# A change to a kernel

A Trainium2 kernel in raw Bass. Each change is traced through the code before it is run; then its result is given, and at the end why.

## The inputs

From the reference program:

~~~python
kernel_name = 'mk_gnn_resnorm_d2_gnn_r8_46cb7a'
~~~

The reference program's inputs, by name, type and shape:

~~~text
x: float32 [6250, 256]
src: int32 [106250]
dst: int32 [106250]
L0_gnn_hyperedge_attr: float32 [1250, 256]
L0_gnn_W: float32 [256, 256]
L0_gnn_att: float32 [1, 8, 64]
L1_gnn_W_gc: float32 [256, 256]
L1_gnn_b_gc: float32 [256]
L1_gnn_W_res: float32 [256, 256]
L1_gnn_b_res: float32 [256]
L1_gnn_Wg: float32 [256, 64]
L1_gnn_bg: float32 [64]
L1_gnn_w1: float32 [64, 256, 512]
L1_gnn_b1: float32 [64, 512]
L1_gnn_w2: float32 [64, 512, 256]
L1_gnn_b2: float32 [64, 256]
L1_gnn_gamma: float32 [256]
L1_gnn_beta: float32 [256]
~~~

## The kernel

This version passes the check below. Parts that the changes do not touch are left out, as marked.

~~~python
from contextlib import ExitStack
import concourse.bass as bass
from concourse import mybir
F32 = mybir.dt.float32
F16 = mybir.dt.float16
BF16 = mybir.dt.bfloat16
I32 = mybir.dt.int32
I16 = mybir.dt.int16
ALU = mybir.AluOpType
ACT = mybir.ActivationFunctionType
X = mybir.AxisListType.X
P = 128
NODES, FEAT = 6250, 256
NTILE = -(-NODES // P)
LAST = NODES - (NTILE - 1) * P
EDGES = 106250
# ... lines 17 to 21 left out
PAIR = 2 * P
NT = -(-2 * (EDGES // PAIR + NTILE) // 16) * 16
NTM = 4 * P
HEADS, CH = 8, 32
HYPER = 1250
# ... lines 27 to 32 left out
MT = (2 * NODES) // P + EXPERTS
ZCOLS = 7 * FEAT
assert MT % 7 == 0 and NT // 2 <= NTM
# ... lines 36 to 40 left out
assert 0 < EREST < P and P * NT < 2 * MIDDLE + 2048
# ... lines 42 to 67 left out
class EdgeScatter:
# ... lines 69 to 71 left out
    def on(self, pool):
        self.pool, self.bound = pool, pool.to_reg(P * NT - 1)
        return self
    def columns(self, first, last):
        for c in range(first, last):
# ... lines 77 to 79 left out
            self.pool.indirect_dma_start(self.table[:, :], bass.IndirectOffsetOnAxis(ap=self.slot[:, c:c + 1], axis=0),
                                         self.pay[:, c, :], None, bounds_check=self.bound,
# ... lines 82 to 90 left out
def phase_rank(nc, k):
    with ExitStack() as ctx:
        sb = lambda n, s, d: ctx.enter_context(nc.sbuf_tensor(n, s, d))
        ps = lambda n, s, d: ctx.enter_context(nc.psum_tensor(n, s, d))
        sem = k.sem
        key = sb("key", [P, 2, ECOL], I32)
        keyi = sb("keyi", [P, 2, ECOL], I32)
# ... lines 98 to 106 left out
        offi = sb("offi", [NTILE, ECOL], I32)
# ... lines 108 to 111 left out
        tilesi = sb("tilesi", [P, NTILE], I32)
# ... lines 113 to 118 left out
        tabi = sb("tabi", [P, 3, 4], I32)
        fill = sb("fill", [P, NT, 2], F32)
# ... lines 121 to 131 left out
        s_T = sem("column_totals_summed")
# ... lines 133 to 144 left out
        eqa = k.big1[:, :, :].rearrange("p i n -> p (i n)").bitcast(F16)[:, 0:EQA * ECOL].rearrange("p (b t) -> p b t", b=EQA)
        eq = [eqa[:, b, :] if b < EQA else eqb[:, b - EQA, :] for b in range(NTILE)]
        @block.sync
        def _(sp):
# ... lines 149 to 155 left out
            for j in range(3):
                sp.dma_start(k.tab[j, :].rearrange("(p t) -> p t", p=P), tabi[:, j, :]).then_inc(s_out, 16)
# ... lines 158 to 187 left out
        def _(act):
            act.wait_ge(s_const, 8)
            act.activation(upper16[:, :], k.upper[:, :], ACT.Copy).then_inc(s_u16, 1)
        @block.tensor
        def _(pe):
            pe.wait_ge(s_const, 8)
            pe.wait_ge(s_u16, 1)
            for j in range(2):
# ... lines 196 to 200 left out
                last.then_inc(s_T, 1)
# ... lines 202 to 217 left out
        def _(dve):
# ... lines 219 to 221 left out
            for j in range(2):
                o(dve.tensor_scalar(keyi[:, 1, :], key[:, j, :], 7, None, ALU.arith_shift_right))
                o(dve.tensor_copy(bucket[:, :], keyi[:, 1, :]))
                for b in range(NTILE):
                    dve.tensor_scalar(eq[b], bucket[:, :], float(b), None, ALU.is_equal).then_inc(s_eq, 1)
# ... lines 227 to 234 left out
                dve.wait_ge(s_T, j + 1)
# ... lines 236 to 269 left out
                o(dve.scalar_tensor_tensor(slot[:, :], keyi[:, 0, :], float(NT), keyi[:, 1, :], ALU.mult, ALU.add))
# ... lines 271 to 274 left out
                o(dve.tensor_tensor(cmp[:, :, :], ends[:, :].unsqueeze(1).to_broadcast([P, 4, NTILE]),
                                    tnum[:, :].unsqueeze(2).to_broadcast([P, 4, NTILE]), ALU.is_le))
# ... lines 277 to 282 left out
def phase_place(nc, k):
    with ExitStack() as ctx:
        sb = lambda n, s, d: ctx.enter_context(nc.sbuf_tensor(n, s, d))
# ... lines 286 to 295 left out
        oht = sb("onehot_tile", [P, RING, NT], F16)
# ... lines 297 to 300 left out
        HNT = NT // 2
# ... lines 302 to 307 left out
        s_mm = sem("projected")
        s_cp = sem("projection_copied")
        s_oh = sem("place_onehots_ready")
# ... lines 311 to 315 left out
        idle = k.idle
        block = ctx.enter_context(nc.Block())
        @block.sync
        def _(sp):
# ... lines 320 to 322 left out
            with sp.Fori(0, NTILE // 2) as i:
# ... lines 324 to 328 left out
            for c in range(HCH):
                t = NTILE + c
                rows = min(P, HYPER - c * P)
                sp.wait_ge(s_xfree, t + 1)
                sp.dma_start(xin[0:rows, t % 2, :], k.attr[c * P:c * P + rows, :]).then_inc(s_x[t % 2], 16)
                if rows < P:
                    sp.dma_start(xin[rows:rows + 1, t % 2, :], k.attr[HYPER - 1:HYPER, :]).then_inc(s_x[t % 2], 16)
# ... lines 336 to 344 left out
        def _(act):
            act.sem_inc(s_xfree, 2)
            act.sem_inc(s_cp, 2)
            def project(t, u, dst):
                act.wait_ge(s_tr, t + 1)
                act.activation(xT[:, u, :, :], pT[:, u, :, :], ACT.Copy).then_inc(s_xT, 1)
                act.wait_ge(s_mm, t + 1)
                act.sem_inc(idle["act"], 1)
                act.activation(dst, pX[:, u, 0:FEAT], ACT.Copy).then_inc(s_cp, 1)
            row = lambda t: k.big1[:, bass.ds(t, 1), :].rearrange("p a n -> p (a n)")
            with act.Fori(0, NTILE // 2) as i:
# ... lines 356 to 361 left out
            act.activation(bTs[:, 0:BANK], pC[0:HEADS, :], ACT.Copy, scale=-1.0).then_inc(s_bTs, 1)
            act.activation(bTs[:, BANK:2 * BANK], pX[0:HEADS, 0, :], ACT.Copy, scale=-1.0).then_inc(s_bTs, 1)
            act.activation(bTs[:, 2 * BANK:HCH * P], pX[0:HEADS, 1, 0:2 * P], ACT.Copy, scale=-1.0).then_inc(s_bTs, 1)
        @block.tensor
        def _(pe):
# ... lines 367 to 373 left out
            def place(n, r):
                pe.wait_ge(s_oh, n * 3 + 3)
# ... lines 376 to 381 left out
            def transpose(u, loaded):
                pe.wait_ge(s_x[u], loaded)
# ... lines 384 to 387 left out
            def project(t, u):
# ... lines 389 to 394 left out
                last.then_inc(s_mm, 1)
            with pe.Fori(0, NTILE // 2) as i:
# ... lines 397 to 416 left out
        def _(dve):
# ... lines 418 to 421 left out
            with dve.Fori(0, PLACED // RING) as i:
                for r in range(RING):
# ... lines 424 to 426 left out
                    at = lambda q: k.place[:, q, bass.ds(n, 1)]
                    e = k.pay1[:, bass.ds(n, 1), :].rearrange("p a b -> p (a b)")
                    for q in range(2):
                        dve.tensor_scalar(ohp[:, r, q, :], k.iota16[:, 0:P], at(0), e[:, q:q + 1], ALU.is_equal, ALU.mult).then_inc(s_oh, 1)
                    dve.tensor_scalar(oht[:, r, :], k.iota16[:, 0:NT], at(1), None, ALU.is_equal).then_inc(s_oh, 1)
            dve.wait_ge(s_w, 32)
            def logits(dst, rows, n, half):
                w = attb[:, :, half * CH:(half + 1) * CH].unsqueeze(1).to_broadcast([P, n, HEADS, CH])
                pv = prod[:, 0:n * FEAT].rearrange("p (i h c) -> p i h c", h=HEADS, c=CH)
                o(dve.tensor_tensor(pv, rows.rearrange("p i (h c) -> p i h c", c=CH), w, ALU.mult))
                o(dve.tensor_reduce(dst, pv, X, ALU.add))
            for r in range(NTILE // 7):
                dve.wait_ge(s_cp, 7 * r + 9)
                logits(k.a[:, 7 * r:7 * r + 7, :], k.big1[:, 7 * r:7 * r + 7, :], 7, 0)
# ... lines 441 to 447 left out
def phase_count(nc, k):
    with ExitStack() as ctx:
        sb = lambda n, s, d: ctx.enter_context(nc.sbuf_tensor(n, s, d))
        sem = k.sem
        Q, U = 4, 4
        edges = sb("edges", [P, NT, 2], F32)
        tab = sb("tabrow", [1, NTM], I32)
# ... lines 455 to 460 left out
        fill = sb("fillD", [P, NT, 2], F32)
        run = ctx.enter_context(nc.psum_tensor("running", [P, 3 * BANK], F32))
        s_in, loaded = k.inputs(32)
# ... lines 464 to 466 left out
        s_oh = sem("onehots_ready")
        s_mm = sem("counted")
# ... lines 469 to 477 left out
        idle = k.idle
        block = ctx.enter_context(nc.Block())
        @block.sync
        def _(sp):
            sp.dma_start(edges[:, :, :], k.SS.rearrange("(p t) c -> p t c", p=P)).then_inc(s_in, 16)
            sp.dma_start(tab[:, :], k.tab[0:1, :]).then_inc(s_in, 16)
            sp.wait_ge(s_z, 7)
            sp.dma_start(k.DS.rearrange("(p t) c -> p t c", p=P), fill[:, :, :]).then_inc(s_fill, 16)
            sp.wait_ge(s_in, loaded)
            sp.wait_ge(s_ed, 1)
            sp.dma_start(k.SS.rearrange("(p t) c -> p t c", p=P), edges[:, :, :]).then_inc(s_tot, 16)
            with sp.Fori(0, NT // Q) as i:
                for q in range(Q // 2):
                    bucket = sp.value_load(tab[0:1, bass.ds(i * (Q // 2) + q, 1)], min_val=0, max_val=NTILE)
# ... lines 492 to 514 left out
        def _(dve):
# ... lines 516 to 522 left out
            dve.wait_ge(s_in, loaded)
            dve.tensor_tensor(edges[:, :, :], edges[:, :, :], k.placed[:, :, :], ALU.add).then_inc(s_ed, 1)
            dve.wait_ge(s_ed, 1)
            with dve.Fori(0, NT // (U * Q)) as i:
                for u in range(U):
# ... lines 528 to 530 left out
                    for q in range(Q):
                        e = edges[:, bass.ds(n * Q + q, 1), :].rearrange("p a b -> p (a b)")
                        dve.tensor_scalar(ohn[:, u, q, :], k.iota16[:, 0:P], e[:, 0:1], None, ALU.is_equal).then_inc(s_oh, 1)
                        dve.tensor_scalar(ohe[:, u, q, :], k.iota16[:, :], e[:, 1:2], None, ALU.is_equal).then_inc(s_oh, 1)
        @block.tensor
        def _(pe):
# ... lines 537 to 539 left out
            last.then_inc(s_mm, 1)
            pe.wait_ge(s_mm, 1)
            pe.sem_inc(s_used, U)
            with pe.Fori(0, NT // (U * Q)) as i:
                for u in range(U):
                    n = i * U + u
                    for q in range(Q):
                        pe.wait_ge(s_oh, n * (2 * Q) + 2 * q + 2)
# ... lines 548 to 553 left out
                        last.then_inc(s_mm, 1)
                    pe.wait_ge(s_mm, n * Q + Q + 1)
                    pe.sem_inc(s_used, 1)
        @block.scalar
        def _(act):
            act.sem_inc(s_evac, 1)
            act.wait_ge(s_z, 7)
            act.wait_ge(s_in, loaded)
            def snapshot(b, u):
                ends = act.value_load(k.ends[0:1, bass.ds(b, 1)], min_val=1, max_val=NT)
                act.wait_ge(s_mm, ends + 1)
# ... lines 565 to 567 left out
                act.activation(snap[:, u, :], run[:, 0:HC], ACT.Copy, accum_out=k.degrun[:, bass.ds(b, 1)]).then_inc(s_snap, 1)
# ... lines 569 to 584 left out
            with act.Fori(1, NTILE // 2) as i:
# ... lines 586 to 600 left out
def phase_softmax(nc, k):
    with ExitStack() as ctx:
        sb = lambda n, s, d: ctx.enter_context(nc.sbuf_tensor(n, s, d))
# ... lines 604 to 636 left out
        idle = k.idle
# ... lines 638 to 640 left out
        def _(sp):
# ... lines 642 to 648 left out
            with sp.Fori(0, NTILE // 2 - 1) as i:
# ... lines 650 to 658 left out
        def _(dve):
# ... lines 660 to 678 left out
            def scale(i, u, g):
# ... lines 680 to 682 left out
                dve.tensor_tensor(xs[:, hs, :], row(k.big1, i)[:, g * HALF * CH:(g + 1) * HALF * CH].rearrange("p (h c) -> p h c", c=CH),
                                  rs[:, u, hs].unsqueeze(2).to_broadcast([P, HALF, CH]), ALU.mult).then_inc(s_xs, 1)
            def half(i, u, g, before, loaded):
# ... lines 686 to 693 left out
                if g == 0:
                    dve.wait_ge(s_lc[u], loaded)
# ... lines 696 to 705 left out
            def bucket(i, u, loaded):
                half(i, u, 0, True, loaded)
# ... lines 708 to 710 left out
            with dve.Fori(0, NTILE // 2) as i:
# ... lines 712 to 716 left out
            wide = dinv[:, :].unsqueeze(2).to_broadcast([P, NTILE, HEADS])
# ... lines 718 to 727 left out
        def _(act):
# ... lines 729 to 732 left out
            def split(i, u):
                act.activation(ai[:, u, :], row(a2, i), ACT.Copy).then_inc(s_ai, 1)
# ... lines 735 to 748 left out
            def keep(i, u):
                act.wait_ge(s_xs, i * 2 + 2)
                act.sem_inc(idle["act"], 1)
                act.activation(row(nt, i), ntop[:, u, :], ACT.Copy)
                act.activation(row(k.rD, i), rs[:, u, :], ACT.Copy).then_inc(s_kept, 1)
            def half(i, u, g, before, more):
                def ahead(j):
                    if g == 0:
                        lower(i, u, HALF + j, i * HEADS + j + 1)
                    elif more:
# ... lines 759 to 763 left out
                if g == 0 and more:
# ... lines 765 to 775 left out
            def bucket(i, u, before, more):
                half(i, u, 0, before, more)
                half(i, u, 1, before, more)
            split(0, 0)
            for h in range(HALF):
                lower(0, 0, h, None)
            bucket(0, 0, False, True)
            with act.Fori(0, NTILE // 2 - 1) as i:
                bucket(i * 2 + 1, 1, True, True)
                bucket(i * 2 + 2, 0, True, True)
            bucket(NTILE - 2, 1, True, True)
            bucket(NTILE - 1, 0, True, False)
            keep(NTILE - 1, 0)
        @block.tensor
        def _(pe):
            pe.wait_ge(s_z, 2)
            for g in range(2):
                for c, w in banks(0, HC):
                    last = pe.matmul(OE[:, g, c:c + w], Pb[:, 0, 0:P], Pb[:, 0, c:c + w], start=True, stop=True)
            last.then_inc(s_pm, 1)
            pe.wait_ge(s_pm, 1)
            pe.sem_inc(s_pm, 1)
            with pe.Fori(0, NTILE) as i:
                for g in range(2):
                    pe.wait_ge(s_xs, i * 2 + g + 1)
                    pe.sem_inc(idle["pe"], 1)
                    for c, w in banks(0, HYPER):
                        for j in range(HALF):
                            h = g * HALF + j
                            last = pe.matmul(OE[CH * j:CH * j + CH, g, c:c + w], xs[:, h, :], Pb[:, h, c:c + w],
                                             start=False, stop=True, skip_group_check=True)
                    last.then_inc(s_pm, 1)
def phase_messages_back(nc, k):
    with ExitStack() as ctx:
        sb = lambda n, s, d: ctx.enter_context(nc.sbuf_tensor(n, s, d))
        ps = lambda n, s, d: ctx.enter_context(nc.psum_tensor(n, s, d))
        sem = k.sem
        Q, B = 4, 4
        NI = NT // Q
        ROW = FEAT + HEADS
        Rl = sb("R_last", [P, HYPER], F32)
        binv = sb("binv", [P, HYPER], F32)
# ... lines 818 to 824 stand in the diff
        rest = sb("u_rest", [P, NTILE, 2 * HEADS], F32)
        uq = sb("uq", [P, 2, Q // 2, 3, 2 * HEADS], BF16)
        rows = sb("rowsS", [P, B, Q, ROW], F32)
        z = sb("zS", [P, Q, HEADS], F32)
        low = sb("lowS", [P, Q, HEADS], F32)
        w = sb("wS", [P, 2, Q, HEADS], F32)
        pO = ps("pO", [P, 2, Q, P], F32)
        pU = ps("pU", [P, 2, BANK], F32)
        pm = ps("pmS", [P, 2 * (Q // 2), BANK], F32)
        s_in, loaded = k.inputs(48)
        s_bc = sem("column_sums")
        s_sc = sem("oe_scaled")
        s_tp = sem("oe_transposed")
        s_oe = sem("oe_ready")
        s_tb = sem("hyperedge_rows_stored")
        s_z = sem("messages_zeroed")
        s_u3 = sem("u_parts_ready")
        s_idx = sem("source_idx_ready")
        s_oh = sem("source_oh_ready")
        s_g = [sem("hyperedge_rows_gathered%d" % b) for b in range(B)]
        s_T = sem("oh_transposed")
        s_Tc = sem("oh_transposes_copied")
        s_uq = sem("bucket_u_copied")
        s_U = sem("edge_u_summed")
        s_arg = sem("edge_exponents_ready")
        s_e = sem("edge_exps_ready")
        s_mul = sem("rows_weighted")
        s_mm = sem("messages_summed")
        s_add = sem("messages_kept")
        idle = k.idle
        block = ctx.enter_context(nc.Block())
        @block.sync
        def _(sp):
            sp.dma_start(Rl[:, :], k.total[:, 0:HYPER]).then_inc(s_in, 16)
            sp.dma_start(edges[:, :, :], k.SS.rearrange("(p t) c -> p t c", p=P)).then_inc(s_in, 16)
            sp.dma_start(tab[:, :], k.tab[2:3, :]).then_inc(s_in, 16)
            sp.wait_ge(s_oe, HCH // 2 + 1)
            sp.dma_start(k.OEB.rearrange("(c p) n -> p c n", p=P), oeb[:, :, :]).then_inc(s_tb, 16)
        @block.gpsimd
# ... lines 864 to 877 stand in the diff
            for c, n in banks(0, HYPER):
                last = pe.matmul(pm[:, c // BANK, 0:n], k.ones[:, :], Rl[:, c:c + n], start=True, stop=True)
            last.then_inc(s_bc, 1)
            pe.wait_ge(s_sc, 1)
            for r in range(HCH // 2):
                if r >= 2:
                    pe.wait_ge(s_oe, r)
                for c in range(2):
                    for g in range(2):
                        last = pe.transpose(pO[:, r % 2, 2 * c + g, :], k.oeT[:, g, (2 * r + c) * P:(2 * r + c + 1) * P],
                                            k.ident[:, :])
                last.then_inc(s_tp, 1)
            pe.wait_ge(s_oe, HCH // 2 + 1)
            def transpose(n, u):
                pe.wait_ge(s_oh, n + 1)
                pe.wait_ge(s_Tc, n + 1)
                pe.sem_inc(idle["pe"], 1)
                for q in range(Q):
                    last = pe.transpose(pO[:, u % 2, q, :], oh[:, u % B, q, :], k.ident[:, :])
                last.then_inc(s_T, 1)
            def edge_u(n, u):
                pe.wait_ge(s_Tc, n + 3)
                pe.wait_ge(s_uq, n * (Q // 2) + Q // 2)
                pe.wait_ge(s_arg, n + 1)
                pe.sem_inc(idle["pe"], 1)
                for q in range(Q):
                    for part in range(3):
                        last = pe.matmul(pU[:, u % 2, q * 2 * HEADS:(q + 1) * 2 * HEADS], ohT[:, u % 2, q, :],
                                         uq[:, u % 2, q // 2, part, :], start=(part == 0), stop=(part == 2))
                last.then_inc(s_U, 1)
            def sums(n, u):
                pe.wait_ge(s_mul, n + 1)
                pe.sem_inc(idle["pe"], 1)
                for q in range(Q):
                    g = q // 2
                    if q % 2 == 0:
                        pe.wait_ge(s_add, n * (Q // 2) + g + 1)
                        pe.sem_inc(idle["pe"], 1)
                    last = pe.matmul(pm[:, (u % 2) * (Q // 2) + g, 0:FEAT], oh[:, u % B, q, :], rows[:, u % B, q, 0:FEAT],
                                     start=(q % 2 == 0), stop=(q % 2 == 1))
                    if q % 2:
                        last.then_inc(s_mm, 1)
            transpose(0, 0)
            transpose(1, 1)
            edge_u(0, 0)
            def step(n, u, left):
                if left > 1:
                    edge_u(n + 1, u + 1)
                if left > 2:
                    transpose(n + 2, u + 2)
                sums(n, u)
            with pe.Fori(0, NI // B - 1) as i:
                for u in range(B):
                    step(i * B + u, u, B)
            for u in range(B):
                step(NI - B + u, u, B - u)
        @block.scalar
        def _(act):
            act.wait_ge(s_in, loaded)
            for r in range(HCH // 2):
                act.wait_ge(s_tp, r + 1)
                act.activation(oeb[:, 2 * r:2 * r + 2, 0:FEAT], pO[:, r % 2, :, :].rearrange("p (c g) n -> p c (g n)", c=2),
# ... lines 940 to 963 stand in the diff
                    copy(n + 2, u + 2)
            with act.Fori(0, NI // B - 1) as i:
                for u in range(B):
                    step(i * B + u, u, B)
            for u in range(B):
                step(NI - B + u, u, B - u)
        @block.vector
        def _(dve):
            o = k.order.on(dve)
            dve.sem_inc(s_U, 2)
            dve.sem_inc(s_arg, 2)
            dve.sem_inc(s_add, Q)
            o(dve.tensor_copy(u3[:, :, 0, :], k.u[:, :, :]))
            o(dve.tensor_tensor(rest[:, :, :], k.u[:, :, :], u3[:, :, 0, :], ALU.subtract))
            o(dve.tensor_copy(u3[:, :, 1, :], rest[:, :, :]))
            o(dve.tensor_tensor(rest[:, :, :], rest[:, :, :], u3[:, :, 1, :], ALU.subtract))
# ... lines 980 to 985 stand in the diff
            o(dve.reciprocal(binv[:, :], binv[:, :]))
            o(dve.tensor_tensor(k.oeT[:, :, 0:HYPER], k.oeT[:, :, 0:HYPER],
                                binv[:, :].unsqueeze(1).to_broadcast([P, 2, HYPER]), ALU.mult))
# ... lines 989 to 1001 stand in the diff
                dve.wait_ge(s_U, n + 3)
                dve.wait_ge(s_g[u % B], gathered)
                dve.sem_inc(idle["dve"], 1)
                o(dve.scalar_tensor_tensor(low[:, :, :], b, 0.2, uu[:, :, HEADS:], ALU.mult, ALU.add))
                o(dve.tensor_tensor(z[:, :, :], b, uu[:, :, 0:HEADS], ALU.add))
                o(dve.tensor_tensor(z[:, :, :], z[:, :, :], low[:, :, :], ALU.max))
                dve.tensor_scalar(z[:, :, :], z[:, :, :], 0.0, None, ALU.min).then_inc(s_arg, 1)
            def weigh(n, u):
# ... lines 1010 to 1043 stand in the diff
                                k.rD[:, :, :].unsqueeze(3).to_broadcast([P, NTILE, HEADS, CH]), ALU.mult))
def phase_first_norm(nc, k):
    with ExitStack() as ctx:
        sb = lambda n, s, d: ctx.enter_context(nc.sbuf_tensor(n, s, d))
        sem = k.sem
        K = 7
        xc = sb("xc", [P, 2, K, FEAT], F32)
        sq = sb("sq", [P, 2, K, FEAT], F32)
        mean = sb("mean", [P, NTILE], F32)
        var = sb("var", [P, NTILE], F32)
        dsq = sb("dsq", [P, NTILE], F32)
        s_x = [sem("xc_loaded0"), sem("xc_loaded1")]
        s_z = sem("xc_zeroed")
        s_used = sem("xc_used")
        s_v = sem("variance_ready")
        s_sd = sem("deviation_ready")
        s_h = sem("h_ready")
        s_st = [sem("h_stored0"), sem("h_stored1")]
        block = ctx.enter_context(nc.Block())
        @block.sync
        def _(sp):
            for r in range(NTILE // K):
                u = r % 2
                if r < 2:
                    sp.wait_ge(s_z, 1)
                else:
                    sp.wait_ge(s_used, r - 1)
                full = K if r < NTILE // K - 1 else K - 1
                sp.dma_start(xc[:, u, 0:full, :], k.x[r * K * P:(r * K + full) * P, :].rearrange("(i p) n -> p i n", p=P)).then_inc(s_x[u], 16)
                if full < K:
                    sp.dma_start(xc[0:LAST, u, full, :], k.x[(NTILE - 1) * P:NODES, :]).then_inc(s_x[u], 16)
            for r in range(NTILE // K):
                sp.wait_ge(s_h, r + 1)
                sp.dma_start(k.H[r * K * P:(r + 1) * K * P, :].rearrange("(i p) n -> p i n", p=P), sq[:, r % 2, :, :]).then_inc(s_st[r % 2], 16)
            sp.wait_ge(s_st[0], 64)
            sp.wait_ge(s_st[1], 48)
        @block.scalar
        def _(act):
            act.wait_ge(s_v, 1)
# ... lines 1083 to 1085 left out
        def _(dve):
# ... lines 1087 to 1089 left out
            bc = lambda t, r: t[:, r * K:(r + 1) * K].unsqueeze(2).to_broadcast([P, K, FEAT])
            for r in range(NTILE // K):
                y = k.big1[:, r * K:(r + 1) * K, :]
# ... lines 1093 to 1106 left out
            for r in range(NTILE // K):
                y = k.big1[:, r * K:(r + 1) * K, :]
# ... lines 1109 to 1112 left out
def phase_gather(nc, k):
    with ExitStack() as ctx:
        sb = lambda n, s, d: ctx.enter_context(nc.sbuf_tensor(n, s, d))
        ps = lambda n, s, d: ctx.enter_context(nc.psum_tensor(n, s, d))
        sem = k.sem
        Q, B = 4, 4
        edges = sb("edgesT", [P, NT, 2], F32)
        tab = sb("tabrowT", [1, NTM], I32)
        idx = sb("idx", [P, NT], I32)
        oh = sb("ohT", [P, B, Q, P], F32)
        rows = sb("rows", [P, B, Q, FEAT + 1], F32)
# ... lines 1124 to 1127 left out
        s_in, loaded = k.inputs(32)
        s_m0 = sem("m_zeroed")
        s_idx = sem("idx_ready")
        s_oh = sem("oh_ready")
        s_g = [sem("rows_gathered%d" % b) for b in range(B)]
        s_mm = sem("rows_summed")
        s_add = sem("m_added")
        idle = k.idle
        block = ctx.enter_context(nc.Block())
        NI = NT // Q
        @block.sync
        def _(sp):
            sp.dma_start(edges[:, :, :], k.DS.rearrange("(p t) c -> p t c", p=P)).then_inc(s_in, 16)
            sp.dma_start(tab[:, :], k.tab[1:2, :]).then_inc(s_in, 16)
# ... lines 1142 to 1147 left out
        def _(pool):
            bound = pool.to_reg(NTILE * P - 1)
            pool.wait_ge(s_idx, 1)
            for n in range(NI):
                if n >= B:
                    pool.wait_ge(s_mm, (n - B) * (Q // 2) + Q // 2)
                for q in range(Q):
                    pool.indirect_dma_start(rows[:, n % B, q, 0:FEAT], None, k.H[:, :],
                                            bass.IndirectOffsetOnAxis(ap=idx[:, n * Q + q:n * Q + q + 1], axis=0),
                                            bounds_check=bound).then_inc(s_g[n % B], 16)
        @block.tensor
        def _(pe):
            with pe.Fori(0, NI // B) as i:
                for u in range(B):
                    n = i * B + u
                    pe.wait_ge(s_oh, n + 1)
                    pe.wait_ge(s_g[u], i * (16 * Q) + 16 * Q)
                    pe.sem_inc(idle["pe"], 1)
                    for q in range(Q):
# ... lines 1167 to 1170 left out
                        last = pe.matmul(pm[:, (u % 2) * (Q // 2) + g, 0:FEAT + 1], oh[:, u, q, :], rows[:, u, q, :],
                                         start=(q % 2 == 0), stop=(q % 2 == 1))
                        if q % 2:
                            last.then_inc(s_mm, 1)
        @block.vector
        def _(dve):
            dve.sem_inc(s_add, Q)
            dve.memset(rows[:, :, :, FEAT:], 1.0).then_inc(s_m0, 1)
            dve.memset(zero[:, :], 0.0).then_inc(s_z, 1)
            dve.wait_ge(s_in, loaded)
            dve.tensor_copy(idx[:, :], edges[:, :, 1]).then_inc(s_idx, 1)
            dve.memset(k.big2[:, :, :], 0.0).then_inc(s_m0, 1)
            dve.wait_ge(s_m0, 2)
            def prepare(n, u):
                dve.tensor_tensor(oh[:, u, :, :], k.iota[:, :].unsqueeze(1).to_broadcast([P, Q, P]),
                                  edges[:, bass.ds(n * Q, Q), 0:1].to_broadcast([P, Q, P]), ALU.is_equal).then_inc(s_oh, 1)
            def add(n, u, more):
                to = [dve.value_load(tab[0:1, bass.ds(n * (Q // 2) + g, 1)], min_val=0, max_val=NTILE - 1) for g in range(Q // 2)]
                dve.wait_ge(s_mm, n * (Q // 2) + Q // 2)
                dve.sem_inc(idle["dve"], 1)
                if more:
                    prepare(n + B, u)
                for g in range(Q // 2):
                    m = k.big2[:, bass.ds(to[g], 1), :].rearrange("p a n -> p (a n)")
                    dve.wait_ge(s_add, n * (Q // 2) + g + Q)
                    dve.tensor_tensor(m, m, pm[:, (u % 2) * (Q // 2) + g, 0:FEAT + 1], ALU.add).then_inc(s_add, 1)
            for u in range(B):
                prepare(u, u)
            with dve.Fori(0, NI // B - 1) as i:
                for u in range(B):
                    add(i * B + u, u, True)
            for u in range(B):
                add(NI - B + u, u, False)
def phase_route(nc, k):
    with ExitStack() as ctx:
        sb = lambda n, s, d: ctx.enter_context(nc.sbuf_tensor(n, s, d))
# ... lines 1207 to 1228 left out
        e3i = sb("e3i", [P, E], I32)
# ... lines 1230 to 1232 left out
        t2i = sb("t2i", [P, 2], I32)
# ... lines 1234 to 1238 left out
        s_w, loaded = k.inputs(96)
# ... lines 1240 to 1245 left out
        s_mm = sem("x3_summed")
# ... lines 1247 to 1259 left out
        idle = k.idle
        block = ctx.enter_context(nc.Block())
        def tiles(eng, body):
            with eng.Fori(0, NTILE // 2) as i:
# ... lines 1264 to 1266 left out
        def skewed(eng, step):
            step(-2, 0, 1, 0, 0)
            step(-1, 1, 1, 1, 0)
            with eng.Fori(0, NTILE // 2 - 1) as i:
                for u in range(2):
                    step(i * 2 + u, u, 1, 1, 1)
            step(NTILE - 3, 0, 1, 1, 1)
            step(NTILE - 2, 1, 0, 1, 1)
            step(NTILE - 1, 0, 0, 0, 1)
# ... lines 1276 to 1287 left out
        def _(pool):
# ... lines 1289 to 1292 left out
            def body(t, u):
                pool.wait_ge(s_tr, t + 1)
                pool.sem_inc(idle["pool"], 1)
                pool.tensor_copy(st[:, u, 2:4, :].rearrange("p c n -> p (c n)"),
                                 k.big1[:, bass.ds(t, 1), :].rearrange("p a n -> p (a n)")).then_inc(s_x, 1)
            tiles(pool, body)
        @block.tensor
        def _(pe):
            pe.wait_ge(s_w, loaded)
            pe.sem_inc(s_tr, 2)
            pe.sem_inc(s_mm, 2)
# ... lines 1304 to 1318 left out
            def multiply(t, u):
# ... lines 1320 to 1324 left out
                last.then_inc(s_mm, 1)
# ... lines 1326 to 1332 left out
            def step(t, u, one, two, three):
                if one:
                    transpose(t + 2, u)
                if three:
                    transpose3(t, u)
                if two:
                    multiply(t + 1, 1 - u)
                if three:
                    logits(t, u)
            skewed(pe, step)
# ... lines 1343 to 1350 left out
        def _(act):
# ... lines 1352 to 1356 left out
            def copy(t, u):
                act.wait_ge(s_mm, t + 1)
                act.wait_ge(s_tr, t + 3)
                act.sem_inc(idle["act"], 1)
                act.activation(sT[:, u, :, :], pT[:, u, :, :], ACT.Copy).then_inc(s_sT, 1)
            def copy3(t, u):
                act.wait_ge(s_tr3, t + 1)
                act.sem_inc(idle["act"], 1)
                act.activation(x3T[:, u, :, :].rearrange("p c n -> p (c n)"), p3[:, u, 0:2 * P], ACT.Copy).then_inc(s_x3T, 1)
            def keep(t, u):
                act.wait_ge(s_x3, t + 3)
                act.sem_inc(idle["act"], 1)
                act.activation(k.big2[:, bass.ds(t, 1), 0:FEAT].rearrange("p a n -> p (a n)"), x3[:, u, :],
                               ACT.Copy).then_inc(s_keep, 1)
            def step(t, u, one, two, three):
                if one:
                    copy(t + 2, u)
                if three:
                    copy3(t, u)
                if two:
                    keep(t + 1, 1 - u)
            skewed(act, step)
# ... lines 1379 to 1381 left out
        def _(dve):
# ... lines 1383 to 1389 left out
            dve.wait_ge(s_w, loaded)
# ... lines 1391 to 1397 left out
            def add(t, u):
                dve.wait_ge(s_mm, t + 3)
                dve.wait_ge(s_keep, t + 1)
                dve.sem_inc(idle["dve"], 1)
                dve.tensor_tensor(x3[:, u, :], pX[:, u, 0:FEAT], bias[:, 0, :], ALU.add).then_inc(s_x3, 1)
# ... lines 1403 to 1407 left out
            def step(t, u, one, two, three):
                if one and (isinstance(t, int) is False or t < NTILE - 3):
                    stage(t + 3, 1 - u)
                if two:
                    add(t + 1, 1 - u)
                if three:
                    logits(t, u)
            stage(0, 0)
            skewed(dve, step)
            dve.wait_ge(s_L, NTILE + 2)
            dve.wait_ge(s_cst, 2)
            wide = lambda t: t.unsqueeze(2).to_broadcast([P, NTILE, E])
            num = k.iota[:, 0:E].unsqueeze(1).to_broadcast([P, NTILE, E])
            for j in range(2):
# ... lines 1422 to 1425 left out
                o(dve.tensor_tensor(A[j][:, :, :], num, wide(first[:, :]), ALU.is_equal))
# ... lines 1427 to 1450 left out
            o(dve.tensor_tensor(cmp2[:, :, :], e3[:, 1, :].unsqueeze(1).to_broadcast([P, 2, E]),
                                tn2[:, :].unsqueeze(2).to_broadcast([P, 2, E]), ALU.is_le))
# ... lines 1453 to 1461 left out
            o(dve.tensor_tensor(rank[:, :, :], rank[:, :, :], e3[:, 2, :].unsqueeze(1).to_broadcast([P, NTILE, E]), ALU.add))
# ... lines 1463 to 1470 left out
def phase_dispatch(nc, k):
    with ExitStack() as ctx:
        sb = lambda n, s, d: ctx.enter_context(nc.sbuf_tensor(n, s, d))
        sem = k.sem
        idx = sb("didx", [P, 2, 2], I32)
        rows = sb("drows", [P, 2, FEAT], F32)
        s_st = sem("rows_staged")
        s_sc = [sem("rows_scattered0"), sem("rows_scattered1")]
        idle = k.idle
        block = ctx.enter_context(nc.Block())
        @block.scalar
        def _(act):
            def stage(t, u, used):
# ... lines 1484 to 1486 left out
                act.activation(idx[:, u, :], k.sidx[:, bass.ds(t, 1), :].rearrange("p a n -> p (a n)"), ACT.Copy).then_inc(s_st, 1)
                act.activation(rows[:, u, :], k.big2[:, bass.ds(t, 1), 0:FEAT].rearrange("p a n -> p (a n)"), ACT.Copy).then_inc(s_st, 1)
            for u in range(2):
                stage(u, u, None)
            with act.Fori(1, NTILE // 2) as i:
# ... lines 1492 to 1495 left out
        def _(pool):
            bound = pool.to_reg(MT * P - 1)
            def scatter(t, u):
                pool.wait_ge(s_st, t * 2 + 2)
                pool.sem_inc(idle["pool"], 1)
                for j in range(2):
                    pool.indirect_dma_start(k.xbuf[:, :], bass.IndirectOffsetOnAxis(ap=idx[:, u, j:j + 1], axis=0),
                                            rows[:, u, :], None, bounds_check=bound, oob_is_err=False).then_inc(s_sc[u], 16)
            with pool.Fori(0, NTILE // 2) as i:
# ... lines 1505 to 1509 left out
def phase_experts(nc, k):
    with ExitStack() as ctx:
        sb = lambda n, s, d: ctx.enter_context(nc.sbuf_tensor(n, s, d))
# ... lines 1513 to 1515 left out
        B = 4
        tab = sb("etab", [1, 2 * P], I32)
# ... lines 1518 to 1529 left out
        s_in, loaded = k.inputs(32)
# ... lines 1531 to 1536 left out
        s_g = sem("gelu_ready")
# ... lines 1538 to 1541 left out
        idle = k.idle
        block = ctx.enter_context(nc.Block())
        def tiles(eng, body):
            with eng.Fori(0, MT // B) as i:
# ... lines 1546 to 1549 left out
        def _(sp):
            sp.dma_start(tab[:, :], k.etab[:, :]).then_inc(s_in, 16)
            sp.dma_start(b1r[:, :], k.b1[:, :]).then_inc(s_in, 16)
            sp.wait_ge(s_in, loaded)
            def load(t, u, i):
                e = sp.value_load(tab[0:1, bass.ds(t, 1)], min_val=0, max_val=EXPERTS - 1)
# ... lines 1556 to 1563 left out
        def _(pe):
            pe.wait_ge(s_in, loaded)
# ... lines 1566 to 1572 left out
            def hidden(t, w, loaded):
                u = w % 2
                pe.wait_ge(s_ld[w], loaded)
# ... lines 1576 to 1581 left out
                pe.wait_ge(s_g, t + 1)
# ... lines 1583 to 1588 left out
            def outputs(t, w):
# ... lines 1590 to 1593 left out
                pe.wait_ge(s_g, t + 3)
# ... lines 1595 to 1599 left out
            with pe.Fori(0, MT // B) as i:
# ... lines 1601 to 1605 left out
        def _(act):
            act.wait_ge(s_in, loaded)
            act.sem_inc(s_g, 2)
            act.wait_ge(s_b, 1)
            def body(t, u, i):
                e = act.value_load(tab[0:1, bass.ds(t, 1)], min_val=0, max_val=EXPERTS - 1)
# ... lines 1612 to 1616 left out
                last.then_inc(s_g, 1)
            tiles(act, body)
        @block.vector
        def _(dve):
# ... lines 1621 to 1624 left out
            def rows(t, u):
# ... lines 1626 to 1632 left out
            rows(0, 0)
            with dve.Fori(0, MT // B) as i:
                for u in range(B):
                    rows(i * B + u + 1, u + 1)
# ... lines 1637 to 1639 left out
        def _(pool):
# ... lines 1641 to 1647 left out
            with pool.Fori(0, MT // 2) as i:
# ... lines 1649 to 1651 left out
def phase_combine(nc, k):
    with ExitStack() as ctx:
        sb = lambda n, s, d: ctx.enter_context(nc.sbuf_tensor(n, s, d))
        sem = k.sem
        idx = sb("cidx", [P, 2, 2], I32)
        rows = sb("crows", [P, 2, 2, FEAT], F32)
        s_idx = sem("cidx_ready")
        s_g = [sem("y_gathered0"), sem("y_gathered1")]
        s_add = sem("y_added")
        idle = k.idle
        block = ctx.enter_context(nc.Block())
        @block.gpsimd
        def _(pool):
            bound = pool.to_reg(MT * P - 1)
            def gather(t, u):
                pool.wait_ge(s_idx, t + 1)
                pool.sem_inc(idle["pool"], 1)
                for j in range(2):
                    pool.indirect_dma_start(rows[:, u, j, :], None, k.ybuf[:, :],
                                            bass.IndirectOffsetOnAxis(ap=idx[:, u, j:j + 1], axis=0),
                                            bounds_check=bound).then_inc(s_g[u], 16)
            with pool.Fori(0, NTILE // 2) as i:
# ... lines 1674 to 1677 left out
        def _(dve):
            def prepare(t, u):
                dve.tensor_copy(idx[:, u, :], k.gidx[:, bass.ds(t, 1), :].rearrange("p a n -> p (a n)")).then_inc(s_idx, 1)
            def add(t, u, i):
                y = k.big2[:, bass.ds(t, 1), 0:FEAT].rearrange("p a n -> p (a n)")
                dve.wait_ge(s_g[u], i * 32 + 32)
                dve.sem_inc(idle["dve"], 1)
                for j in range(2):
                    dve.scalar_tensor_tensor(y, rows[:, u, j, :], k.gate[:, j, bass.ds(t, 1)], y, ALU.mult, ALU.add).then_inc(s_add, 1)
                    dve.wait_ge(s_add, t * 2 + j + 1)
                    dve.sem_inc(idle["dve"], 1)
            for u in range(2):
                prepare(u, u)
            with dve.Fori(0, NTILE // 2 - 1) as i:
                for u in range(2):
                    add(i * 2 + u, u, i)
                    prepare(i * 2 + u + 2, u)
            add(NTILE - 3, 0, NTILE // 2 - 1)
            prepare(NTILE - 1, 0)
            add(NTILE - 2, 1, NTILE // 2 - 1)
            add(NTILE - 1, 0, NTILE // 2)
def phase_last_norm(nc, k):
    with ExitStack() as ctx:
        sb = lambda n, s, d: ctx.enter_context(nc.sbuf_tensor(n, s, d))
# ... lines 1702 to 1716 left out
        s_in, loaded = k.inputs(32)
# ... lines 1718 to 1730 left out
        idle = k.idle
        block = ctx.enter_context(nc.Block())
        @block.sync
        def _(sp):
            sp.dma_start(gb[:, 0, :], k.gamma.partition_broadcast(P)).then_inc(s_in, 16)
            sp.dma_start(gb[:, 1, :], k.beta.partition_broadcast(P)).then_inc(s_in, 16)
            for r in range(NR):
                sp.wait_ge(s_o, r + 1)
                full = K if r < NR - 1 else K - 1
                sp.dma_start(k.out[r * K * P:(r * K + full) * P, :].rearrange("(i p) n -> p i n", p=P),
                             k.big1[:, r * K:r * K + full, :]).then_inc(s_out, 16)
            sp.dma_start(k.out[(NTILE - 1) * P:NODES, :], k.big1[0:LAST, NTILE - 1, :]).then_inc(s_out, 16)
            sp.wait_ge(s_out, stored)
        @block.gpsimd
        def _(pool):
            pool.affine_select(out=mask[:, :], in_=k.ones[:, 0:1], compare_op=ALU.is_ge, fill=0.0,
                               base=LAST - 1, pattern=[[0, 1]], channel_multiplier=-1).then_inc(s_mask, 1)
            pool.wait_ge(s_in, loaded)
            pool.tensor_tensor(k.big1[:, :, :], k.big1[:, :, :], gb[:, 1, :].unsqueeze(1).to_broadcast([P, NTILE, FEAT]),
# ... lines 1750 to 1756 left out
        def _(act):
# ... lines 1758 to 1765 left out
            with act.Fori(0, NR) as r:
# ... lines 1767 to 1769 left out
                for c in range(K):
                    t = bass.ds(r * K + c, 1)
                    last = act.activation(sq[:, 0, c, :], k.big1[:, t, :].rearrange("p a n -> p (a n)"), ACT.Square,
# ... lines 1773 to 1777 left out
        def _(dve):
# ... lines 1779 to 1781 left out
            dve.wait_ge(s_in, loaded)
# ... lines 1783 to 1787 left out
            o(dve.tensor_tensor(y, y, mean[:, :].unsqueeze(1).to_broadcast([P, NTILE, FEAT]), ALU.subtract))
# ... lines 1789 to 1803 left out
            o(dve.tensor_tensor(y, y, scale[:, :].unsqueeze(1).to_broadcast([P, NTILE, FEAT]), ALU.mult))
            dve.wait_ge(s_xb, 1)
            tile = lambda m, r, c: m[:, bass.ds(r * K + c, 1), 0:FEAT].rearrange("p a n -> p (a n)")
            with dve.Fori(0, NR) as r:
                o.enter(r, 2)
                for c in range(K):
                    last = dve.scalar_tensor_tensor(tile(k.big1, r, c), tile(k.big2, r, c), 1.0, tile(k.big1, r, c), ALU.mult, ALU.add,
# ... lines 1811 to 1821 left out
            with dve.Fori(0, NR) as r:
                for c in range(K):
                    t = bass.ds(r * K + c, 1)
                    last = dve.tensor_scalar(tile(k.big1, r, c), tile(k.big1, r, c), mu[:, t], var[:, t], ALU.add, ALU.mult)
# ... lines 1826 to 1828 left out
def gnn_resnorm_kernel(nc, x, src, dst, attr, W, att, W_gc, b_gc, W_res, b_res, Wg, bg, w1, b1, w2, b2, gamma, beta, out):
    with ExitStack() as ctx:
# ... lines 1831 to 1839 left out
        k.idle = {e: k.sem("idle_" + e) for e in ("pool", "act", "pe", "sp", "dve")}
# ... lines 1841 to 1844 left out
        sb = lambda n, s, d: ctx.enter_context(nc.sbuf_tensor(n, s, d))
        k.SS = k.dram("slots_by_source", (P * NT, 2), F32)
        k.DS = k.dram("slots_by_target", (P * NT, 2), F32)
        k.tab = k.dram("tile_tables", (3, NTM), I32)
        k.LC = k.dram("negative_log_counts", (NTILE, P, HC), F32)
        k.total = k.dram("total_counts", (P, HC), F32)
        k.OEB = k.dram("hyperedge_rows", (HCH * P, FEAT + HEADS), F32)
# ... lines 1852 to 1854 left out
        k.etab = k.dram("expert_of_tile", (1, 2 * P), I32)
# ... lines 1856 to 1862 left out
        k.ends = sb("ends_int", [P, NTILE], I32)
# ... lines 1864 to 1866 left out
        k.big1 = sb("big1", [P, NTILE, FEAT], F32)
        lasting, k.sem = k.sem, early_sem
        sort = ExitStack()
        with sort:
            k.oeT = sort.enter_context(nc.sbuf_tensor("oeT", [P, 2, HCH * P], F32))
            with ExitStack() as edges:
                eb = lambda n, s, d: edges.enter_context(nc.sbuf_tensor(n, s, d))
                k.iota16 = eb("iota16", [P, HC], F16)
                k.degrun = eb("running_degree", [P, NTILE], F32)
                k.slotD = eb("target_slot", [P, ECOL], I32)
                k.pay = eb("pay", [P, 2, ECOL, 2], F32)
                k.targets = EdgeScatter(k.DS, k.slotD, k.pay[:, 1, :, :], [k.sem("target_edges_scattered0"), k.sem("target_edges_scattered1")])
                with ExitStack() as sources:
                    ub = lambda n, s, d: sources.enter_context(nc.sbuf_tensor(n, s, d))
                    k.slotS = ub("source_slot", [P, ECOL], I32)
                    k.pay1 = ub("pay_plus_one", [P, PLACED, 2], F32)
                    k.place = ub("place", [P, 2, PLACED], F32)
                    k.placed = ub("placed", [P, NT, 2], F32)
# ... lines 1885 to 1918 left out
~~~

## The check

Each version is built for the chip and then run in the instruction-level simulator with its race detector on. The run must end, and the outputs must be finite and agree with the reference within bounds. A version can fail by a data race, a semaphore race, a deadlock, NaN or inf, wrong values, a read of memory that it has not written, or a refusal by the build. The simulator fills memory that was never written with NaN and refuses most reads of bytes that still belong to an earlier tile.

## Change 1, to the kernel above

~~~diff
--- before.py
+++ after.py
@@ -818,7 +818,7 @@
         oeb = sb("oeb", [P, HCH, ROW], F32)
         edges = sb("edgesS", [P, NT, 2], F32)
         tab = sb("tabrowS", [1, NTM], I32)
-        idx = sb("idxS", [P, B, Q], I32)
+        idx = sb("idxS", [P, NT], I32)
         oh = sb("ohS", [P, B, Q, P], F32)
         ohT = sb("ohTS", [P, 2, Q, P], BF16)
         u3 = sb("u3", [P, NTILE, 3, 2 * HEADS], BF16)
@@ -864,14 +864,14 @@
         def _(pool):
             bound = pool.to_reg(HCH * P - 1)
             pool.wait_ge(s_tb, 16)
-            with pool.Fori(0, NI // B) as i:
-                for u in range(B):
-                    pool.wait_ge(s_idx, i * B + u + 1)
-                    pool.sem_inc(idle["pool"], 1)
-                    for q in range(Q):
-                        pool.indirect_dma_start(rows[:, u, q, :], None, k.OEB[:, :],
-                                                bass.IndirectOffsetOnAxis(ap=idx[:, u, q:q + 1], axis=0),
-                                                bounds_check=bound).then_inc(s_g[u], 16)
+            pool.wait_ge(s_idx, 1)
+            for n in range(NI):
+                if n >= B:
+                    pool.wait_ge(s_mm, (n - B) * (Q // 2) + Q // 2)
+                for q in range(Q):
+                    pool.indirect_dma_start(rows[:, n % B, q, :], None, k.OEB[:, :],
+                                            bass.IndirectOffsetOnAxis(ap=idx[:, n * Q + q:n * Q + q + 1], axis=0),
+                                            bounds_check=bound).then_inc(s_g[n % B], 16)
         @block.tensor
         def _(pe):
             pe.wait_ge(s_in, loaded)
@@ -940,24 +940,30 @@
                                ACT.Copy).then_inc(s_oe, 1)
             act.activation(oeb[:, :, FEAT:], k.bE[:, :, :], ACT.Copy).then_inc(s_oe, 1)
             act.sem_inc(s_Tc, 2)
-            def copy(n, u):
-                act.wait_ge(s_T, n + 1)
+            def buckets(n, u):
+                at = [act.value_load(tab[0:1, bass.ds(n * (Q // 2) + q, 1)], min_val=0, max_val=NTILE - 1) for q in range(Q // 2)]
                 act.wait_ge(s_U, n + 1)
                 act.sem_inc(idle["act"], 1)
+                for q in range(Q // 2):
+                    act.activation(uq[:, u % 2, q, :, :].rearrange("p s n -> p (s n)"),
+                                   u3[:, bass.ds(at[q], 1), :, :].rearrange("p a s n -> p (a s n)"), ACT.Copy).then_inc(s_uq, 1)
+            def copy(n, u):
+                act.wait_ge(s_U, n + 1)
+                act.wait_ge(s_T, n + 1)
+                act.sem_inc(idle["act"], 1)
                 act.activation(ohT[:, u % 2, :, :], pO[:, u % 2, :, :], ACT.Copy).then_inc(s_Tc, 1)
-                for q in range(Q // 2):
-                    b = act.value_load(tab[0:1, bass.ds(n * (Q // 2) + q, 1)], min_val=0, max_val=NTILE - 1)
-                    act.activation(uq[:, u % 2, q, :, :].rearrange("p s n -> p (s n)"),
-                                   u3[:, bass.ds(b, 1), :, :].rearrange("p a s n -> p (a s n)"), ACT.Copy).then_inc(s_uq, 1)
             def exp(n, u):
                 act.wait_ge(s_arg, n + 3)
                 act.sem_inc(idle["act"], 1)
                 act.activation(w[:, u % 2, :, :], z[:, :, :], ACT.Exp).then_inc(s_e, 1)
             act.wait_ge(s_u3, 1)
-            copy(0, 0)
-            copy(1, 1)
+            for u in range(2):
+                buckets(u, u)
+                copy(u, u)
             exp(0, 0)
             def step(n, u, left):
+                if left > 2:
+                    buckets(n + 2, u + 2)
                 if left > 1:
                     exp(n + 1, u + 1)
                 if left > 2:
@@ -980,6 +986,8 @@
             o(dve.tensor_copy(u3[:, :, 2, :], rest[:, :, :]))
             dve.sem_inc(s_u3, 1)
             dve.memset(k.big1[:, :, :], 0.0).then_inc(s_z, 1)
+            dve.wait_ge(s_in, loaded)
+            dve.tensor_scalar(idx[:, :], edges[:, :, 1], 0.0, None, ALU.max).then_inc(s_idx, 1)
             dve.wait_ge(s_bc, 1)
             for c, n in banks(0, HYPER):
                 o(dve.tensor_scalar(binv[:, c:c + n], pm[:, c // BANK, 0:n], 1.0, None, ALU.max))
@@ -989,13 +997,10 @@
             o(dve.tensor_copy(k.oeT[:, :, HYPER:HC], k.oeT[:, :, HYPER - 1:HYPER]))
             o(dve.memset(k.oeT[:, :, HC:], 0.0))
             dve.sem_inc(s_sc, 1)
-            dve.wait_ge(s_in, loaded)
             dve.wait_ge(s_z, 1)
             def prepare(n, u):
-                cols = bass.ds(n * Q, Q)
-                dve.tensor_scalar(idx[:, u % B, :], edges[:, cols, 1], 0.0, None, ALU.max).then_inc(s_idx, 1)
                 dve.tensor_tensor(oh[:, u % B, :, :], k.iota[:, :].unsqueeze(1).to_broadcast([P, Q, P]),
-                                  edges[:, cols, 0:1].to_broadcast([P, Q, P]), ALU.is_equal).then_inc(s_oh, 1)
+                                  edges[:, bass.ds(n * Q, Q), 0:1].to_broadcast([P, Q, P]), ALU.is_equal).then_inc(s_oh, 1)
             def exponents(n, u, gathered):
                 uu = pU[:, u % 2, 0:Q * 2 * HEADS].rearrange("p (q h) -> p q h", q=Q)
                 b = rows[:, u % B, :, FEAT:]
@@ -1010,34 +1015,45 @@
                 r = rows[:, u % B, :, 0:FEAT].rearrange("p q (h c) -> p q h c", c=CH)
                 dve.wait_ge(s_e, n + 1)
                 dve.tensor_tensor(r, r, w[:, u % 2, :, :].unsqueeze(3).to_broadcast([P, Q, HEADS, CH]), ALU.mult).then_inc(s_mul, 1)
-            def add(n, u):
+            def buckets(n):
+                return [dve.value_load(tab[0:1, bass.ds(n * (Q // 2) + g, 1)], min_val=0, max_val=NTILE - 1) for g in range(Q // 2)]
+            def add(n, u, at):
                 for g in range(Q // 2):
-                    b = dve.value_load(tab[0:1, bass.ds(n * (Q // 2) + g, 1)], min_val=0, max_val=NTILE - 1)
-                    m = k.big1[:, bass.ds(b, 1), :].rearrange("p a n -> p (a n)")
-                    dve.wait_ge(s_mm, n * (Q // 2) + g + 1)
+                    m = k.big1[:, bass.ds(at[g], 1), :].rearrange("p a n -> p (a n)")
                     dve.wait_ge(s_add, n * (Q // 2) + g + Q)
-                    dve.sem_inc(idle["dve"], 1)
                     dve.tensor_tensor(m, m, pm[:, (u % 2) * (Q // 2) + g, 0:FEAT], ALU.add).then_inc(s_add, 1)
             for u in range(B):
                 prepare(u, u)
             exponents(0, 0, 16 * Q)
             weigh(0, 0)
-            def step(n, u, left, gathered):
-                if left > 1:
+            exponents(1, 1, 16 * Q)
+            weigh(1, 1)
+            def step(n, u, gathered, more):
+                at = buckets(n - 1)
+                dve.wait_ge(s_mm, n * (Q // 2))
+                dve.sem_inc(idle["dve"], 1)
+                prepare(n + B - 1, u + B - 1)
+                if more:
                     exponents(n + 1, u + 1, gathered)
+                add(n - 1, u - 1, at)
+                if more:
                     weigh(n + 1, u + 1)
-                if left == B:
-                    dve.wait_ge(s_mm, n * (Q // 2) + Q // 2)
-                    dve.sem_inc(idle["dve"], 1)
-                    prepare(n + B, u)
-                add(n, u)
+            def last(n, u, gathered):
+                at = buckets(n - 1)
+                dve.wait_ge(s_mm, n * (Q // 2))
+                dve.sem_inc(idle["dve"], 1)
+                if n + 1 < NI:
+                    exponents(n + 1, u + 1, gathered)
+                add(n - 1, u - 1, at)
+                if n + 1 < NI:
+                    weigh(n + 1, u + 1)
             with dve.Fori(0, NI // B - 1) as i:
                 o.enter(i, 3 * B)
-                for u in range(B):
-                    step(i * B + u, u, B, i * (16 * Q) + (32 if u == B - 1 else 16) * Q)
+                for u in range(1, B + 1):
+                    step(i * B + u, u, i * (16 * Q) + (32 if u + 1 >= B else 16) * Q, True)
                 o.leave(NI // B - 1)
-            for u in range(B):
-                step(NI - B + u, u, min(B - u, B - 1), 16 * Q * (NI // B))
+            for u in range(1, B + 1):
+                last(NI - B + u, u, 16 * Q * (NI // B))
             dve.wait_ge(s_add, NI * (Q // 2) + Q)
             o(dve.tensor_tensor(k.big1[:, :, :].rearrange("p i (h c) -> p i h c", c=CH),
                                 k.big1[:, :, :].rearrange("p i (h c) -> p i h c", c=CH),
~~~

### Trace

1. The diff, in order.
 - `idx`: `[P, B, Q]` to `[P, NT]` I32.
 - Pool: the `Fori` becomes an unrolled loop over n; it waits once on `s_idx`, then on `s_mm`, and increments `s_g[n % B]` per gather into `rows`.
 - ACT: `copy` is split into `buckets` (u3 to `uq`, `s_uq`) and `copy` (pO to `ohT`, `s_Tc`); `buckets(n + 2)` goes first in `step`.
 - DVE: the whole of `idx` is written after an earlier `s_in` wait. `prepare` loses its idx part.
 - DVE loop: `exponents(1)` and `weigh(1)` move ahead of it; `add` runs one step late and takes its `tab` registers beforehand; `prepare` is for n + 3; the tail uses a new `last`.

2. Sizes. EDGES // 256 = 415, plus 49 = 464, doubled 928, so NT = 928, NI = 232, NI // B = 58. `idx` grows from 64 to 3712 bytes per partition. The printed tiles of this phase come to about 70 KB; `big1` is 50,176 and `oeT` about 10 KB. Even with a second 50 KB buffer this stays well below 208 KiB. Some persistent tiles are left out, so the sum is an estimate, but the growth is small.

3. Who writes `idx` before Pool reads it? `dve.wait_ge(s_in, loaded)` precedes the `tensor_scalar` over all 928 columns, and `s_in` counts the three SP loads (48), none of which waits for DVE. `.then_inc(s_idx, 1)` is on the writer and Pool waits for 1. Nothing rewrites `idx`. The clamp to 0 is kept, so the offsets have the old values. The last slice is n = 231, q = 3: column 927, in range.

4. Is a `rows` slot free when gather n starts? The old order came through `s_idx`, which followed DVE's `s_mm` wait. Now Pool waits for (n - 4) * 2 + 2: n = 4 waits for 2, which is `sums(0)` complete; n = 231 waits for 456, which is `sums(227)`. Those matmuls waited on `s_mul`, so `weigh` of that slot is complete, and its weights came from exponents whose reads had completed. The exponent columns are also free. This closes on the semaphore, without relying on queue order.

5. Gather counts on DVE. `exponents(1, 1, 64)` is slot 1's first. In the loop with i = 0: u = 1 handles n + 1 = 2, waits 64; u = 2 handles 3, waits 64; u = 3 handles 4, slot 0, waits 128; u = 4 handles 5, slot 1, waits 128. At i = 56: u = 3 handles 228 with 56 * 64 + 128 = 3712, and u = 4 handles 229 with 3712. The tail handles 230 and 231 with 3712. Each slot gets 58 gathers of 64, so 3712 is the full count. Could a later gather fill an earlier wait? Gather n + 4 needs `sums(n)`, which comes after DVE's wait for gather n. The Trainium skill's DMA page warns of two DMAs in flight sharing a semaphore; here the four of one slot are awaited only at their joint full count.

6. Coverage of the loops. Trips 0 to 56 give n = 1 to 228: adds 0 to 227, prepares 4 to 231. `last` has n = 229 to 232: adds 228 to 231, and exponents only for 230 and 231. With 0 and 1 in the prologue, every group occurs once. The final table column is 463, inside 512.

7. `oh`: `prepare(n + 3)` overwrites slot (n - 1) % 4. The preceding wait is 2n, reached when `sums(n - 1)` completes. `transpose(n - 1)` came earlier on PE, and the TensorE page says matmuls complete in program order. Both readers are closed. For n = 1, `prepare(4)` writes slot 0 after `s_mm` is 2.

8. `add(n - 1)` reads pm banks ((n - 1) % 2) * 2 + g; the 2n wait covers both g. Is the parity right with `u - 1`? At i = 0, u = 1 it is bank pair 0 for group 0; u = 4 gives pair 1 for group 3. PE rewrites for `sums(n + 1)` only at `s_add` = 2(n + 1) + g + 1, which with 4 initial increments requires `add(n - 1, g)`. Two adds to the same bucket of `big1` are separated by `s_add` at (n - 1) * 2 + g + 4, exactly the count of all earlier adds.

9. `z` is a single buffer. Does `exponents(n + 1)` overwrite it while ACT reads? `weigh(n)` at the previous step waited for `s_e` = n + 1, so `exp(n)` finished. The prologue keeps exponents 0, weigh 0, exponents 1, weigh 1. `w` slot (n + 1) % 2: its reader `weigh(n - 1)` finished before `sums(n - 1)`, which the 2n wait requires before the exponents that release `exp(n + 1)`. Both close.

10. `uq` on ACT. `buckets(n + 2)` waits `s_U` = n + 3; with 2 initial, that is `edge_u(n)` complete, the last reader of this slot. `copy(n + 2)` waits for the same plus `s_T` = n + 3, covering `ohT` and pO. The early increments of `s_uq` all come from ACT in sequence, and `edge_u(n)` asks 2n + 2. The initial DVE increments precede `s_u3`, which ACT awaits. In the tail, left = 4 and 3 give 230 and 231.

11. pU: `edge_u(n + 1)` waits `s_arg` = n + 2, meaning `exponents(n - 1)` finished reading that bank. `exponents(n + 1)` waits `s_U` = n + 4, which is `edge_u(n + 1)`. Neighbouring groups are in different banks, so no collision appears.

12. Is there a cycle? DVE step 1 needs `sums(0)`, needing `weigh(0)` and `s_add` of 1 and 2. `exponents(1)` in the prologue needs `edge_u(1)`, needing `copy(1)` and `buckets(1)`, both before ACT's loop. PE then needs `transpose(2)` with oh 2, prepared in the prologue, and `copy(0)`. `weigh(1)` needs `exp(1)`, behind `buckets(2)`, which needs only `edge_u(0)`. At a general n, DVE needs `sums(n - 1)` and `edge_u(n + 1)`; the latter needs `copy(n + 1)` from ACT step n - 1. `transpose(n + 2)` needs `prepare(n + 2)` from DVE step n - 1, which needs only `sums(n - 2)`. `weigh(n + 1)` needs ACT step n, whose first wait is `edge_u(n)`. Every edge points backward.

13. Registers and order helper. Two `tab` values per step live across `exponents` and `prepare`; phase_gather holds two across `prepare` likewise. `tab` was awaited through `s_in` on both engines. `exponents` has three `o` calls, and four per trip match `o.enter(i, 3 * B)`; the body of `o` is left out. The new `idx` operand is an SBUF fp32 to int32 VectorE operation, as the old one was.

14. Weighing. The riskiest new access is Pool's unrolled gather into `rows`, closed by the wait for (n - 4) * 2 + 2 on `s_mm`. The rotated DVE step is closed by 2n on `s_mm`, `s_e` and `s_add`. No fault was found; what remains is the unseen space total and the order helper. The forecast is a pass.

Verdict before the run: it passes the check (chance of passing: 88 in 100).

### Result

The version passed the check. It also gave the right result on a Trainium2 chip.

## Why change 1 passed

A near version deadlocked:

~~~text
DeadlockException: Deadlock detected!
simulate(): machine quiescent with 5 timeline(s) still parked — deadlock:
  The program has branches, so an instruction said to be still to come may never run.
  Core 0: PL is stuck at I-5852 (DMACopy, kernel.py:872): source_idx_ready (Sem180) is 0 and must be >= 1. Nothing found on this core adds to it.
  Core 0: ACT is stuck at I-7447 (EventSemaphore, just before kernel.py:958): edge_exponents_ready (Sem190) is 2 and must be >= 3. DVE I-7815 (TensorScalarPtr, kernel.py:1012) would add 1, but comes 4 instructions after I-7808, where DVE is stuck; 7 more instructions would add to it.
[cut]
~~~

From that version to this one:

~~~diff
--- before.py
+++ after.py
@@ -987,4 +987,6 @@
             dve.sem_inc(s_u3, 1)
             dve.memset(k.big1[:, :, :], 0.0).then_inc(s_z, 1)
+            dve.wait_ge(s_in, loaded)
+            dve.tensor_scalar(idx[:, :], edges[:, :, 1], 0.0, None, ALU.max).then_inc(s_idx, 1)
             dve.wait_ge(s_bc, 1)
             for c, n in banks(0, HYPER):
@@ -996,5 +998,4 @@
             o(dve.memset(k.oeT[:, :, HC:], 0.0))
             dve.sem_inc(s_sc, 1)
-            dve.wait_ge(s_in, loaded)
             dve.wait_ge(s_z, 1)
             def prepare(n, u):
~~~

The change is most fragile where Pool stops waiting per group on `s_idx` and issues all gathers behind one `pool.wait_ge(s_idx, 1)`. One line satisfies it: `dve.tensor_scalar(idx[:, :], edges[:, :, 1], 0.0, None, ALU.max).then_inc(s_idx, 1)`. It sits after `dve.wait_ge(s_in, loaded)`, which waits only for SP's loads, and before anything on DVE that needs a gather.

The near version had no such write. Its message says `source_idx_ready` "is 0 and must be >= 1. Nothing found on this core adds to it". No gather was issued, so `s_g` stayed short. DVE, stuck at I-7808, was likely at `dve.wait_ge(s_g[u % B], gathered)` in `exponents(0, ...)`; the message does not name that wait. ACT then saw `edge_exponents_ready` at 2 where `exp(0, 0)` needs 3.

Slot reuse, formerly implied by `s_idx`, now rests on `pool.wait_ge(s_mm, (n - B) * (Q // 2) + Q // 2)`: gather 4 waits for 2, gather 231 for 456. The matmuls behind those counts waited on `s_mul`, so weighting and exponent reads of that slot are over. The rotated DVE step waits for 2n on `s_mm` before reusing the `oh` slot of group n - 1 and reading its sums. The deciding rule comes from the code, confirmed by the message: a wait needs an increment that is reached without it.

The trace in hindsight. The forecast was right. Step 3 decided it: it found the only writer of `idx`, its `s_idx` increment and an input wait that does not depend on DVE. Step 4 closed slot reuse and step 12 the cross-engine order. Recounted: 928 columns, 232 groups, 3712 bytes for `idx`, 3712 as the last gather count, 456 as Pool's last `s_mm` wait, table column 463. Step 2 (space total) and step 13 (the order helper's body) rested on left-out lines; the accepted build settles the space, and the passing run shows no fault from the helper on this schedule.

To carry over. When per-group index preparation becomes one up-front write with a single wait, find the one instruction that raises that semaphore and check that nothing before it on its engine depends on the waiter. Then check that slot reuse, once implied by the per-group semaphore, has its own wait.
